# A change to a kernel

A Trainium2 kernel in raw Bass for eight cores. Each change is traced through the code before it is run; then its result is given, and at the end why.

## The inputs

The reference program's inputs, by name, type and shape, before any split over the cores:

~~~text
L0_attn_x: float32 [8, 512, 128]
L0_attn_w_q: float32 [128, 64]
L0_attn_w_k: float32 [128, 64]
L0_attn_w_v1: float32 [128, 64]
L0_attn_w_v2: float32 [64, 128]
L0_ffn_w_gate: int32 [384, 128]
L0_ffn_w_up: int32 [384, 128]
L0_ffn_w_down: int32 [128, 384]
L1_attn_gamma: float32 [128]
L1_attn_beta: float32 [128]
L1_attn_Wq: float32 [128, 1024]
L1_attn_Wv: float32 [128, 1024]
L1_attn_Wr: float32 [128, 1024]
L1_attn_u_bias: float32 [8, 128]
L1_attn_v_bias: float32 [8, 128]
L1_attn_Wout: float32 [1024, 128]
L1_attn_bout: float32 [128]
L1_ffn_w_gate: float32 [352, 128]
L1_ffn_w_up: float32 [352, 128]
L1_ffn_w_down: float32 [128, 352]
L2_attn_w_attn: float32 [128, 384]
L2_attn_w_proj: float32 [128, 128]
L2_attn_embk: float32 [128, 8]
L2_attn_embv: float32 [128, 8]
L2_ffn_w_gate: float32 [352, 128]
L2_ffn_w_up: float32 [352, 128]
L2_ffn_w_down: float32 [128, 352]
L3_attn_Wq_down: float32 [128, 1024]
L3_attn_Wk_down: float32 [128, 1024]
L3_attn_Wv_down: float32 [128, 1024]
L3_attn_Wq_up_c: float32 [64, 4]
L3_attn_Wq_up_e: float32 [64, 4]
L3_attn_Wk_up_c: float32 [64, 4]
L3_attn_Wk_up_e: float32 [64, 4]
L3_attn_Wv_up: float32 [64, 8]
L3_attn_Wc: float32 [128, 128]
L3_ffn_router_w: float32 [128, 8]
L3_ffn_router_b: float32 [8]
L3_ffn_expert_up: float32 [8, 512, 128]
L3_ffn_expert_down: float32 [8, 128, 512]
~~~

## The kernel

This version passes the check below. Parts that the changes do not touch are left out, as marked.

~~~python
from contextlib import ExitStack
import numpy as np
import concourse.bass as bass
from concourse import mybir
F32 = mybir.dt.float32
BF16 = mybir.dt.bfloat16
I32 = mybir.dt.int32
ALU = mybir.AluOpType
ACT = mybir.ActivationFunctionType
AX = mybir.AxisListType
P = 128
D = 128
B, S = 8, 512
NT = S // P
# ... lines 15 to 18 left out
HID4P = HC4 * P
# ... lines 20 to 23 left out
        self.sem, self.step = scope.sem(name), step
    def at(self, n):
        return self.sem, n * self.step
class Slots:
    def __init__(self, scope, name, per):
        self.sem, self.per = scope.sem(name), per
    def at(self, i, n):
        return self.sem, i * self.per + n
class Chain:
    def __init__(self, eng, event):
        self.eng, self.event, self.n = eng, event, 0
    def then(self, instruction):
        self.n += 1
        instruction.then_inc(self.event.sem, 1)
        self.eng.wait_ge(*self.event.at(self.n))
class Scope:
# ... lines 40 to 46 left out
    def sb(self, name, shape, dt=F32):
        return self.stack.enter_context(self.nc.sbuf_tensor(self.prefix + name, shape, dt))
    def ps(self, name, shape, dt=F32):
        return self.stack.enter_context(self.nc.psum_tensor(self.prefix + name, shape, dt))
# ... lines 51 to 57 left out
    def slots(self, name, per):
        return Slots(self, name, per)
def quantise(dve, link, q, src, dst, n):
    nb = n // 16
    blocks = lambda z: z.rearrange("p (b k) -> p b k", k=16)
    each = lambda z: z[:, 0:nb].unsqueeze(2).to_broadcast([P, nb, 16])
    norm, mag, grid, low = q.norm[:, 0:n], q.mag[:, 0:n], q.grid[:, 0:n], q.low[:, 0:n]
    link.then(dve.tensor_reduce(q.peak[:, 0:nb], blocks(src), AX.X, ALU.max, apply_absolute_value=True))
    yield
    link.then(dve.tensor_scalar(q.scale[:, 0:nb], q.peak[:, 0:nb], float(np.float32(1 / 6)), 1e-12, ALU.mult, ALU.max))
    yield
    link.then(dve.reciprocal(q.rscale[:, 0:nb], q.scale[:, 0:nb]))
    yield
    link.then(dve.tensor_tensor(blocks(norm), blocks(src), each(q.rscale), ALU.mult))
    yield
    link.then(dve.tensor_scalar(mag.bitcast(I32), norm.bitcast(I32), 0x7FFFFFFF, None, ALU.bitwise_and))
    yield
    link.then(dve.tensor_scalar(grid, mag, 1.0, None, ALU.max))
    yield
    dve.tensor_scalar(low, mag, 0.25, 0.5, ALU.is_gt, ALU.mult)
    link.then(dve.tensor_tensor(grid.bitcast(I32), grid.bitcast(I32), q.half_step[:, :].to_broadcast([P, n]), ALU.add))
    yield
    link.then(dve.tensor_scalar(grid.bitcast(I32), grid.bitcast(I32), -0x400000, None, ALU.bitwise_and))
    yield
    link.then(dve.scalar_tensor_tensor(grid, mag, 0.75, grid, ALU.is_gt, ALU.mult))
    yield
    link.then(dve.tensor_tensor(grid, grid, low, ALU.max))
    yield
    link.then(dve.scalar_tensor_tensor(grid.bitcast(I32), norm.bitcast(I32), -0x80000000, grid.bitcast(I32), ALU.bitwise_and, ALU.bitwise_or))
    yield
    link.then(dve.tensor_tensor(blocks(dst), blocks(grid), each(q.scale), ALU.mult))
    yield
class QuantBuffers:
    def __init__(self, m, n):
        self.norm, self.mag, self.grid, self.low = [m.sb("q_" + s, [P, n]) for s in ("norm", "mag", "grid", "low")]
        self.half_step = m.sb("q_half_step", [P, 1], I32)
        self.peak, self.scale, self.rscale = [m.sb("q_" + s, [P, n // 16]) for s in ("peak", "scale", "rscale")]
# ... lines 95 to 100 left out
def split3(eng, link, src, parts, rest):
    link.then(eng.tensor_copy(parts[0], src))
    link.then(eng.tensor_tensor(rest, src, parts[0], ALU.subtract))
    link.then(eng.tensor_copy(parts[1], rest))
    link.then(eng.tensor_tensor(parts[2], rest, parts[1], ALU.subtract))
def split_rest(eng, link, src, parts, rest, made):
    link.then(eng.tensor_tensor(rest, src, parts[0], ALU.subtract))
    eng.tensor_copy(parts[1], rest).then_inc(made.sem, 1)
    eng.wait_ge(*made.at(1))
    eng.tensor_tensor(parts[2], rest, parts[1], ALU.subtract).then_inc(made.sem, 1)
def send_parts(eng, dram, parts, made, sem):
    whole = dram[0, :, :]
    for j in range(3):
        dst = bass.AP(whole.tensor, whole.offset + j * HD * HN * S, [[S, HN], [HN * S, HD], [1, S]])
        eng.wait_ge(*made[j])
        eng.dma_start(dst, parts[:, j, :]).then_inc(sem, 16)
def load_terms(eng, dst, dram, groups, sem):
    whole = dram[0, :, :]
    for n, part, step, count in groups:
        src = bass.AP(whole.tensor, whole.offset + part * HD * HN * S, [[step * HD * HN * S, count], [HN * S, HD], [1, HN * S]])
        eng.dma_start(dst[n * HD:(n + count) * HD, :, :].rearrange("r h t -> r (h t)"), src).then_inc(sem, 16)
Q_GROUPS = ((0, 0, 0, 3), (3, 1, 0, 2), (5, 2, 0, 1))
K_GROUPS = ((0, 0, 1, 3), (3, 0, 1, 2), (5, 0, 0, 1))
def ffn_views(rows):
    return rows[:, 0, 0:HID4P], rows[:, 1, 0:HID4P], rows[:, 2, 0:HC4 * D].rearrange("p (c d) -> p c d", c=HC4)
def layers_0_and_1(nc, w, x_in, kept, x_out):
# ... lines 127 to 136 left out
    x_all, x_own, hT_all, hT_first, ln_dram = kept.x_all, kept.x_own, kept.hT_all, kept.hT_first, kept.ln_dram
    x_new = lambda i: x_all[:, i, :, :] if i else x_own[:, :, :]
    with ExitStack() as stack:
# ... lines 140 to 142 left out
        wv1T, wv2, wv = m.sb("wv1T", [KD, P]), m.sb("wv2", [KD, P]), m.sb("wv", [P, P])
        gammaT, betaT = m.sb("gammaT", [P, 1]), m.sb("betaT", [P, 1])
        wint = [m.sb(f"wint{n}", [P, HID], I32) for n in range(3)]
        wg, wu, wd = [m.sb(n, [P, HID]) for n in ("wg", "wu", "wd")]
        half, eps, table_out = m.sb("half", [P, NT]), m.sb("eps", [P, NT]), m.sb("table_out", [P, 1])
# ... lines 148 to 153 stand in the diff
        th, act_in = m.sb("th", [P, 2, S]), m.sb("act_in", [P, 2, S])
        hT = (m.sb("hT", [P, HC, S]), kept.hT)
        low, total, inv = m.sb("low", [P, 2, NT]), m.sb("total", [P, 2, NT]), m.sb("inv", [P, NT])
        prob, probT = m.sb("prob", [P, 3, S]), m.sb("probT", [P, 2, S])
        g_th, g = m.sb("g_th", [P, S]), m.sb("g", [P, 2, S])
        s_out, sg = kept.gates[:, 0, :], kept.gates[:, 1, :]
        ln = m.sb("ln", [P, 2, NT, D])
# ... lines 161 to 171 left out
        wnat1, wnat2 = m.sb("wnat1", [P, 2 * HID4P + HID4]), m.sb("wnat2", [P, 2 * HID4P + HID4])
# ... lines 173 to 175 left out
        wdn = [z.rearrange("p i t d -> p (i t) d") for z in (xn[:, :, :, :], v[:, :, :, :], ln[:, :, :, :])]
        weff = kept.weff
        q4 = QuantBuffers(m, NT * HID4 // 2)
        xn1, xq, xqT = m.sb("xn1", [P, NT * D]), m.sb("xq", [P, NT * D]), m.sb("xqT", [P, S])
        q_all = m.sb("q_all", [P, S, H])
        top, total1, inv1 = [m.sb(n, [P, 2, GROUP]) for n in ("top", "total1", "inv1")]
        mixT = x_all[:, :, :, :].rearrange("p s t d -> p s (t d)")
        hid1 = projected[:, :, :].rearrange("p n t -> p (n t)")[:, 0:NT * HID4]
        hid1T = q_all[:, :, :].rearrange("p t h -> p (t h)")[:, 0:HC4 * S].rearrange("p (c t) -> p c t", c=HC4)
        pY, pF, pG, pU = [m.ps(n, [P, S]) for n in ("pY", "pF", "pG", "pU")]
        pS, pP = m.ps("pS", [P, 2, S]), m.ps("pP", [P, 2, S])
        x_read = [m.sem(f"x_read{s}") for s in range(B)]
        first_loaded, loaded, pool_set = [m.sem(n) for n in ("first_loaded", "loaded", "pool_set")]
# ... lines 189 to 195 stand in the diff
        scored, low_made, exp_made = per("scored", NT), per("low_made", NT), per("exp_made", NT)
# ... lines 197 to 203 stand in the diff
        FFN1_AT = ((0, 1), (2,), (3,))
        query_bank = lambda n: (pU[:, :], pG[:, :], pS[:, 0, :], pS[:, 1, :])[n % 4]
        mix_bank = lambda k: (pP[:, 1, :], pF[:, :])[k % 2]
        weights1_read, ffn1_read, ffn2_read, rows_read, cleared = [m.sem(n) for n in ("weights1_read", "ffn1_read", "ffn2_read", "rows_read", "cleared")]
        ups_read, wdn_read = m.sem("ups_read"), m.sem("wdn_read")
        making_weights2, w2q_made, w2T_ready, w2T_kept = [m.ev(n) for n in ("making_weights2", "w2q_made", "w2T_ready", "w2T_kept")]
        ups_turned, weff_ready, weff_kept = [m.ev(n) for n in ("ups_turned", "weff_ready", "weff_kept")]
        rstd_own, q4_set, xn1_made, making_x, making_weights, xq_made, wq_made = [m.ev(n) for n in ("rstd_own", "q4_set", "xn1_made", "making_x", "making_weights", "xq_made", "wq_made")]
# ... lines 212 to 223 left out
        ffn_weights = lambda layer, wnat: [
            (wnat[:, 0:HID4P].rearrange("p (c d) -> p c d", c=HC4), w[f"L{layer}_wg"].rearrange("(c p) d -> p c d", p=P)),
            (wnat[:, HID4P:2 * HID4P].rearrange("p (c d) -> p c d", c=HC4), w[f"L{layer}_wu"].rearrange("(c p) d -> p c d", p=P)),
            (wnat[:, 2 * HID4P:], w[f"L{layer}_ffn_w_down"])]
        ffn1_weights, ffn2_weights = ffn_weights(1, wnat1), ffn_weights(2, wnat2)
# ... lines 229 to 252 left out
        with nc.Block() as block:
            @block.sync
            def _(sp):
                sp.dma_start(x_all[:, 0, :, :], of_slot(0)).then_inc(x_read[0], 16)
# ... lines 257 to 260 left out
                for s in range(1, B):
                    sp.dma_start(x_all[:, s, :, :], of_slot(s)).then_inc(x_read[s], 16)
                for dst, src in ffn1_weights:
                    sp.dma_start(dst, src).then_inc(ffn1_read, 16)
                for dst, src in ffn2_weights:
                    sp.dma_start(dst, src).then_inc(ffn2_read, 16)
# ... lines 267 to 274 left out
                for s in range(B):
                    sp.wait_ge(*ln_made.at(s, 1))
                    sp.dma_start(ln_rows(s), ln[:, s % 2, :, :]).then_inc(ln_sent[s % 2], 16)
                for sent in ln_sent:
# ... lines 279 to 282 left out
                sp.wait_ge(*lnT_ready.at(B - 1, 1))
# ... lines 284 to 287 left out
            def _(pool):
                pool.memset(half[:, :], -0.5).then_inc(pool_set, 1)
                pool.memset(eps[:, :], EPS).then_inc(pool_set, 1)
                pool.wait_ge(pool_set, 2)
                pool.memset(ones_col[:, :], 1.0).then_inc(q4_set.sem, 1)
                pool.memset(q4.half_step[:, :], 0x1FFFFF).then_inc(q4_set.sem, 1)
                pool.memset(zeros[:, :], 0.0).then_inc(q4_set.sem, 1)
                for up in (upq[:, :, :, :], upk[:, :, :, :], upv[:, :, :]):
# ... lines 296 to 304 stand in the diff
                    pool.tensor_tensor(sg[:, :], s_out[:, :], g[:, i % 2, :], ALU.mult).then_inc(gated.sem, 1)
                    pool.wait_ge(*gated.at(i, 1))
# ... lines 307 to 315 stand in the diff
                        pool.tensor_tensor(rstd1[:, :], rstd1[:, :], half[:, :], ALU.pow).then_inc(rstd_own.sem, 1)
                roots(0)
                for r in ROUNDS:
                    if 0 <= r - 2 < B - 1:
                        gate_and_add(r - 2)
# ... lines 321 to 329 left out
                for k in range(G):
                    pool.wait_ge(*inv1_made.at(k + 1))
                    rows_of = group(prob[:, k % 3, :])
                    pool.tensor_tensor(rows_of, rows_of, inv1[:, k % 2, :].unsqueeze(2).to_broadcast([P, GROUP, P]), ALU.mult).then_inc(normed.sem, 1)
            @block.vector
            def _(dve):
                def centre(i):
                    dve.wait_ge(x_read[i], 16)
                    for t in range(NT):
                        last = dve.bn_stats(stat[:, t, :], x_all[:, i, t, :])
# ... lines 340 to 378 stand in the diff
                        dve.wait_ge(*s_made.at(i - 1, 1))
                    dve.reciprocal(inv[:, :], total[:, i % 2, :]).then_inc(inv_made.sem, 1)
                    dve.wait_ge(*inv_made.at(i, 1))
                    dve.wait_ge(*attended.at(i, NT))
                    if i:
# ... lines 384 to 389 left out
                def add_last(i):
                    dve.wait_ge(*gated.at(i, 1))
                    dve.tensor_tensor(x_new(i), x_all[:, i, :, :], tokens(sg[:, :]), ALU.add).then_inc(x_made.sem, 1)
# ... lines 393 to 399 left out
                    dve.scalar_tensor_tensor(act_in[:, c % 2, :], th[:, c % 2, :], 1.0, pG[:, :], ALU.add, ALU.mult).then_inc(gate_made.sem, 1)
                    dve.wait_ge(*gate_made.at(i, c + 1))
                    if i >= 2:
                        dve.wait_ge(*ffn_ready.at(i - 2, 1))
                    dve.tensor_tensor(hT[i % 2][:, c, :], act_in[:, c % 2, :], pU[:, :], ALU.mult).then_inc(h_made.sem, 1)
# ... lines 405 to 422 stand in the diff
                    by_head = pG[:, 0:HS].rearrange("p (h j) -> p h j", h=H)
                    dve.memset(rel_next[:, :, 0:2], 0.0)
                    dve.tensor_copy(rel_all[:, :, 2 * B], uT[:, :])
                    dve.tensor_copy(rel[:, :, 0:1], by_head[:, :, B - 1:B])
                    dve.tensor_tensor(rel[:, :, 1:B], by_head[:, :, 0:B - 1], is_own[:, :, 1:B], ALU.mult)
# ... lines 428 to 453 left out
                def keep_weights1(n):
                    dve.wait_ge(*w1T_ready.at(n + 1))
                    if n == 0:
                        last = dve.tensor_scalar(wg1[:, :], pS[:, 1, 0:HID4P], 0.5, None, ALU.mult)
                    else:
                        dve.tensor_scalar(wd1[:, 0:2, :], pS[:, 1, 0:2 * D].rearrange("p (c d) -> p c d", c=2), 0.5, None, ALU.mult)
                        last = dve.tensor_scalar(wd1[0:HID4 - 2 * P, 2, :], pS[0:HID4 - 2 * P, 1, 2 * D:3 * D], 0.5, None, ALU.mult)
                    last.then_inc(w1T_kept_dve.sem, 1)
                def drop_late_heads():
                    dve.wait_ge(*pos_spread_dve.at(H // 2))
# ... lines 464 to 477 stand in the diff
                dve.wait_ge(loaded, 16 * len(weights))
                for src, dst, factor in zip(wint, (wg, wu, wd), (0.5, 1.0, 0.5)):
                    last = dve.tensor_scalar(dst[:, :], src[:, :], float(np.float32(1.0 / 127.0)), factor, ALU.mult, ALU.mult)
                last.then_inc(ffn_made.sem, 1)
                for r in ROUNDS:
                    i, a, l = r, r - 1, r - 2
                    front, attends = i < B, 0 <= a < B
                    if attends:
                        lowest(a, 0)
                        lowest(a, 1)
                    if 0 <= l:
                        attention_out(l)
# ... lines 490 to 504 stand in the diff
                            if n > 1:
# ... lines 506 to 516 stand in the diff
                    if attends:
# ... lines 518 to 536 stand in the diff
                    link = Chain(dve, quantising)
                    for part in (hid1[:, 0:NT * HID4 // 2], hid1[:, NT * HID4 // 2:]):
                        yield from quantise(dve, link, q4, part, part, NT * HID4 // 2)
                    dve.sem_inc(hid1_quantised.sem, 1)
                def hidden1(t):
                    dve.wait_ge(*gate1_tanh.at(t + 1))
# ... lines 543 to 546 left out
                    dve.wait_ge(*scored1.at(k + 1))
                    dve.tensor_reduce(top[:, k % 2, :], group(pS[:, k % 2, :]), AX.X, ALU.max, negate=True).then_inc(top_made.sem, 1)
                def inverse(k):
                    dve.wait_ge(*exp1_made.at(k + 1))
                    if k >= 2:
                        dve.wait_ge(*normed.at(k - 1))
# ... lines 553 to 566 stand in the diff
                    quantise_beside1(k, 2)
                    quantise_beside1(k, 2)
                for _ in steps:
                    pass
                g1 = g[:, 0, :]
                dve.wait_ge(*ffn1_tanh.at(1))
# ... lines 573 to 577 left out
                dve.tensor_tensor(x_out[:, :, :], tokens(g1), x_own[:, :, :], ALU.add).then_inc(x1_made.sem, 1)
                dve.wait_ge(*x1_made.at(1))
            @block.scalar
            def _(act):
                def exps(i, t):
# ... lines 583 to 585 left out
                    elif i:
                        act.wait_ge(*probT_ready.at(i - 1, t + 3))
                    n = (t + 1) * P
                    act.activation(prob[:, t % 2, 0:n], pS[:, t % 2, 0:n], ACT.Exp, bias=low[:, i % 2, t:t + 1], scale=-1.0,
                                   accum_out=total[:, i % 2, t:t + 1]).then_inc(exp_made.sem, 1)
                def keep_probT(i, t):
                    act.wait_ge(*probT_ready.at(i, t + 1))
                    if t >= 2:
                        act.wait_ge(*attended.at(i, t - 1))
                    elif i:
                        act.wait_ge(*attended.at(i - 1, t + 3))
                    act.copy(probT[:, t % 2, 0:(t + 1) * P], pP[:, t % 2, 0:(t + 1) * P]).then_inc(probT_kept.sem, 1)
# ... lines 598 to 603 stand in the diff
                def keep_lnT(i):
                    act.wait_ge(*lnT_ready.at(i, 1))
                    spread = hT_all[:, :].rearrange("p (t s) -> p t s", s=B)[:, :, i]
                    if i < 2:
                        act.activation(hT_first[:, i, :], pP[:, 0, :], ACT.Identity, bias=betaT[:, :], scale=gammaT[:, :])
                    act.activation(spread, pP[:, 0, :], ACT.Identity, bias=betaT[:, :], scale=gammaT[:, :]).then_inc(lnT_kept.sem, 1)
# ... lines 610 to 615 left out
                def keep_queries(n):
                    act.wait_ge(*g_kept.at(1))
                    act.wait_ge(*q1_ready.at(n + 1))
                    act.activation(q_all[:, :, n], query_bank(n), ACT.Identity, bias=wqu[:, n:n + 1], scale=C).then_inc(q1_kept_act.sem, 1)
                def spread_positions(heads):
                    act.wait_ge(*pos_biased.at(1))
                    for n in heads:
# ... lines 623 to 628 stand in the diff
                    i, a, l = r, r - 1, r - 2
                    front, attends = i < B, 0 <= a < B
                    if attends:
                        exps(a, 0)
                        exps(a, 1)
                    if front:
# ... lines 635 to 643 left out
                        keep_probT(a, 1)
                    if front:
                        gate(i, 0)
                    if r == B:
                        keep_wqq()
# ... lines 649 to 654 stand in the diff
                        act.wait_ge(*ffn_ready.at(a, 1))
                        if a:
# ... lines 657 to 662 stand in the diff
                        gate(i, 2)
                    if r == B + 1:
                        act.wait_ge(*xqT_ready.at(1))
                        act.copy(xqT[:, :], pS[:, 0, :]).then_inc(xqT_kept.sem, 1)
                        keep_wvo(1)
                        for n in range(0, H, 2):
                            keep_queries(n)
                            if n == 0:
                                act.wait_ge(*w1T_ready.at(2))
                                act.copy(wu1[:, :], pS[:, 0, 0:HID4P]).then_inc(w1T_kept_act.sem, 1)
# ... lines 673 to 686 left out
                def exps1(k):
# ... lines 688 to 692 left out
                    for b in range(GROUP):
                        cut = slice(b * P, (b + 1) * P)
                        last = act.activation(prob[:, k % 3, cut], pS[:, k % 2, cut], ACT.Exp, bias=top[:, k % 2, b:b + 1],
# ... lines 696 to 702 left out
                def keep_layer2(n):
                    act.wait_ge(*w2T_ready.at(n + 1))
                    wg2, wu2, wd2 = kept.ffn2
                    if n < 2:
                        last = act.copy((wg2, wu2)[n], (pG, pU)[n][:, 0:HID4P])
# ... lines 708 to 721 left out
                def keep_mix(k):
                    act.wait_ge(*mixed.at(k + 1))
                    act.activation(mixT[:, :, k * GT:(k + 1) * GT].rearrange("p h t -> p t h"), mix_bank(k).rearrange("p (t h) -> p t h", h=H),
                                   ACT.Identity, bias=betaT[:, :], scale=gammaT[:, :]).then_inc(mix_kept.sem, 1)
# ... lines 726 to 749 left out
            def _(pe):
                def scores(i, t):
                    if t >= 2:
                        pe.wait_ge(*exp_made.at(i, t - 1))
                    elif i:
# ... lines 755 to 759 left out
                def turn(i, t):
# ... lines 761 to 763 left out
                    elif t == 0 and i >= 2:
                        pe.wait_ge(*lnT_kept.at(i - 2, 1))
                    elif t == 1 and i + 1 < B:
                        pe.wait_ge(*xT_kept.at(i + 1, 1))
                    elif i:
# ... lines 769 to 772 left out
                def turn_ln(i):
                    pe.wait_ge(*ln_made.at(i, 1))
# ... lines 775 to 778 left out
                    for t in range(NT):
                        last = pe.transpose(pP[:, 0, t * P:(t + 1) * P], ln[:, i % 2, t, :], ident[:, :])
                    last.then_inc(lnT_ready.sem, 1)
                def turn_x(i):
                    pe.wait_ge(*xn_made.at(i, 1))
                    if i >= 2:
                        pe.wait_ge(*probT_kept.at(i - 2, NT))
                    elif i:
                        pe.wait_ge(*xT_kept.at(i - 1, 1))
                    for t in range(NT):
                        last = pe.transpose(pP[:, 1, t * P:(t + 1) * P], xn[:, i % 2, t, :], ident[:, :])
                    last.then_inc(xT_ready.sem, 1)
# ... lines 791 to 853 left out
                def queries(n):
                    if n >= 4:
                        pe.wait_ge(*(q1_kept_dve if n % 2 else q1_kept_act).at(n // 2 - 1))
                    elif n >= 2:
                        pe.wait_ge(*(w1T_kept_act.at(1) if n == 2 else w1T_kept_dve.at(2)))
                    elif n:
# ... lines 860 to 869 left out
                def turn_weights(n):
                    if n == 0:
                        pe.wait_ge(*wq_made.at(1))
                    elif n == 1:
# ... lines 874 to 876 left out
                    for c in range(HC4):
                        rows_of = P if n < 2 else min(P, HID4 - c * P)
                        last = pe.transpose(pS[0:rows_of, (n + 1) % 2, c * P:(c + 1) * P], wnat1[:, n * HID4P + c * P:n * HID4P + c * P + rows_of], ident[:, :])
# ... lines 880 to 960 left out
                def gate_up1(t):
# ... lines 962 to 964 left out
                    elif t == 3:
# ... lines 966 to 1005 left out
                def turn_layer2(n):
                    if n == 0:
                        pe.wait_ge(*hid1_made.at(NT))
                        pe.wait_ge(*w2q_made.at(1))
                    elif n == 2:
                        pe.wait_ge(*w2T_kept.at(1))
                    for c in range(HC4):
                        rows_of = P if n < 2 else min(P, HID4 - c * P)
                        last = pe.transpose((pG, pU, pG)[n][0:rows_of, c * P:(c + 1) * P], wnat2[:, n * HID4P + c * P:n * HID4P + c * P + rows_of], ident[:, :])
# ... lines 1015 to 1070 left out
def layer2(nc, w, kept, x_in, x_out):
# ... lines 1072 to 1079 left out
    with ExitStack() as stack:
# ... lines 1081 to 1094 left out
        q4 = QuantBuffers(m, NT * HID4 // 2)
# ... lines 1096 to 1098 left out
        stat, mv, rstd = m.sb("stat", [P, NT, 6]), m.sb("mv", [P, NT, 2]), m.sb("rstd", [P, NT])
        xn, xnT = m.sb("xn", [P, NT, D]), m.sb("xnT", [P, S])
# ... lines 1101 to 1134 left out
        stats_made = m.ev("stats_made")
        quantising = m.ev("quantising")
        centred, rstd_made, xn_made = m.ev("centred"), m.ev("rstd_made"), m.ev("xn_made")
        xT_ready, xT_kept = m.ev("xT_ready"), m.ev("xT_kept")
# ... lines 1139 to 1192 left out
        with nc.Block() as block:
            @block.sync
            def _(sp):
# ... lines 1196 to 1244 left out
            def _(pool):
                pool.memset(half[:, :], -0.5).then_inc(pool_set, 1)
                pool.memset(eps[:, :], EPS).then_inc(pool_set, 1)
                pool.memset(q4.half_step[:, :], 0x1FFFFF).then_inc(pool_set, 1)
# ... lines 1249 to 1252 left out
                pool.wait_ge(*centred.at(1))
                pool.tensor_tensor(rstd[:, :], mv[:, :, 1], eps[:, :], ALU.add).then_inc(rstd_made.sem, 1)
                pool.wait_ge(*rstd_made.at(1))
                pool.tensor_tensor(rstd[:, :], rstd[:, :], half[:, :], ALU.pow).then_inc(rstd_made.sem, 1)
# ... lines 1257 to 1260 left out
                link = Chain(pool, made_places)
                link.then(pool.tensor_scalar(minus_last[:, :], last_k[:, :], -1.0, None, ALU.mult))
                link.then(pool.tensor_tensor(place_k[:, :], place_last[:, :].to_broadcast([HD, R]), place_k[:, :], ALU.subtract))
                link.then(pool.tensor_tensor(place_v[:, :], place_v[:, :], every_last_v[:, :], ALU.subtract))
                split3(pool, link, place_k[:, :], [z[:, :] for z in place_p], place_rest[:, :])
                for n, (_, j) in enumerate(TERMS):
# ... lines 1267 to 1269 left out
            def _(dve):
                dve.wait_ge(pool_set, 3)
                def normalise():
                    for t in range(NT):
                        last = dve.bn_stats(stat[:, t, :], x_in[:, t, :])
                    last.then_inc(stats_made.sem, 1)
                    dve.wait_ge(*stats_made.at(1))
                    for t in range(NT):
                        last = dve.bn_aggr(mv[:, t, :], stat[:, t, :])
                    last.then_inc(centred.sem, 1)
                    dve.wait_ge(*rstd_made.at(2))
                    for t in range(NT):
                        last = dve.tensor_scalar(xn[:, t, :], x_in[:, t, :], mv[:, t, 0:1], rstd[:, t:t + 1], ALU.subtract, ALU.mult)
                    last.then_inc(xn_made.sem, 1)
                    dve.wait_ge(*xn_made.at(1))
                normalise()
                for _ in quantise(dve, Chain(dve, quantising), q4, xn[:, :, :].rearrange("p t d -> p (t d)"), xq[:, :], NT * D):
                    pass
                dve.sem_inc(xq_made.sem, 1)
                link = Chain(dve, chain)
# ... lines 1290 to 1305 left out
                def quantise_hidden():
                    for part in (hid[:, 0:NT * HID4 // 2], hid[:, NT * HID4 // 2:]):
                        yield from quantise(dve, link, q4, part, part, NT * HID4 // 2)
                steps = quantise_hidden()
# ... lines 1310 to 1328 left out
                for n in range(ITEMS + 3):
# ... lines 1330 to 1333 left out
                    if n % 2 == 1 and NORM_FROM * NT <= n < NORM_AT * NT:
                        next(steps, None)
                    if n == NORM_AT * NT:
                        for _ in steps:
                            pass
                        dve.sem_inc(hid_quantised.sem, 1)
                for _ in steps:
                    pass
# ... lines 1342 to 1359 left out
            def _(act):
                act.wait_ge(*xT_ready.at(1))
# ... lines 1362 to 1371 left out
                act.activation(kf[:, :], pS[:, 2, :], ACT.Identity, bias=minus_last[:, :], scale=-float(np.float32(HD ** -0.5))).then_inc(k_kept.sem, 1)
# ... lines 1373 to 1386 left out
                for t in range(NT):
# ... lines 1388 to 1392 left out
                    act.activation(th[:, t % 2, :], gate_bank(t)[:, 0:HID4], ACT.Tanh, scale=0.5).then_inc(gate_tanh.sem, 1)
                def exps(n):
# ... lines 1395 to 1401 left out
                    act.activation(prob[:, h % 3, at_prob(n):at_prob(n) + k_of(n)], pS[:, n % SB, 0:k_of(n)], ACT.Exp, bias=low[:, n:n + 1], scale=-1.0,
# ... lines 1403 to 1418 left out
                def gate():
                    act.wait_ge(*ffn_ready.at(1))
                    act.activation(g_th[:, :, :], pA[:, :].rearrange("p (t d) -> p t d", t=NT), ACT.Tanh, scale=0.5).then_inc(g_tanh.sem, 1)
# ... lines 1422 to 1435 left out
            def _(pe):
                for _ in range(WARMING):
                    pe.matmul(pY[:, 0:HID4P], wg[:, 0:P], wu[:, :], start=True, stop=True)
                pe.wait_ge(first_loaded, 16 * len(first_weights))
                pe.wait_ge(*xn_made.at(1))
                for t in range(NT):
                    last = pe.transpose(pS[:, 0, t * P:(t + 1) * P], xn[:, t, :], ident[:, :])
                last.then_inc(xT_ready.sem, 1)
# ... lines 1444 to 1471 left out
                for t in range(NT):
# ... lines 1473 to 1476 left out
                    elif t == 2:
                        pe.wait_ge(*k_kept.at(1))
                        pe.wait_ge(*v_kept.at(1))
                    elif t == NT - 1:
# ... lines 1481 to 1571 left out
def layer3(nc, w, kept, x_in, x_out, result, result_sent):
    PIECES = 3
    with ExitStack() as stack:
# ... lines 1575 to 1583 left out
        stat, mv, rstd = m.sb("stat", [P, NT, 6]), m.sb("mv", [P, NT, 2]), m.sb("rstd", [P, NT])
        xn, xnT = m.sb("xn", [P, NT, D]), m.sb("xnT", [P, S])
# ... lines 1586 to 1608 left out
        stats_made = m.ev("stats_made")
        centred, rstd_made, xn_made = m.ev("centred"), m.ev("rstd_made"), m.ev("xn_made")
        xT_ready, xT_kept = m.ev("xT_ready"), m.ev("xT_kept")
# ... lines 1612 to 1644 left out
        with nc.Block() as block:
            @block.sync
            def _(sp):
# ... lines 1648 to 1666 left out
            def _(pool):
# ... lines 1668 to 1672 left out
                def roots():
                    pool.wait_ge(*centred.at(1))
                    pool.tensor_tensor(rstd[:, :], mv[:, :, 1], eps[:, :], ALU.add).then_inc(rstd_made.sem, 1)
                    pool.wait_ge(*rstd_made.at(1))
                    pool.tensor_tensor(rstd[:, :], rstd[:, :], half[:, :], ALU.pow).then_inc(rstd_made.sem, 1)
# ... lines 1678 to 1684 left out
            def _(dve):
                def normalise():
                    for t in range(NT):
                        last = dve.bn_stats(stat[:, t, :], x_in[:, t, :])
                    last.then_inc(stats_made.sem, 1)
                    dve.wait_ge(*stats_made.at(1))
                    for t in range(NT):
                        last = dve.bn_aggr(mv[:, t, :], stat[:, t, :])
                    last.then_inc(centred.sem, 1)
                    dve.wait_ge(*rstd_made.at(2))
                    for t in range(NT):
                        last = dve.tensor_scalar(xn[:, t, :], x_in[:, t, :], mv[:, t, 0:1], rstd[:, t:t + 1], ALU.subtract, ALU.mult)
                    last.then_inc(xn_made.sem, 1)
                normalise()
                link = Chain(dve, chain)
# ... lines 1700 to 1733 left out
                def add_expert(e):
# ... lines 1735 to 1737 left out
                    for t in range(NT):
                        part, share = down_bank(e)[:, t * D:(t + 1) * D], comb[:, t, e:e + 1]
                        if e == 0:
                            last = dve.tensor_scalar(acc[:, t, :], part, share, None, ALU.mult)
                        else:
                            last = dve.scalar_tensor_tensor(acc[:, t, :], part, share, acc[:, t, :], ALU.mult, ALU.add)
                    last.then_inc(added.sem, 1)
                dve.wait_ge(pool_set, 4)
                for kind, n, part in plan:
# ... lines 1747 to 1751 left out
                    if kind == "turn_low":
                        dve.wait_ge(*lowT_ready.at(1))
                        split3(dve, link, X[5][0:ITEMS, 0:P], [z[:, :] for z in lowp], rest_low[:, :])
                        dve.sem_inc(low_split.sem, 1)
                    if kind == "down" and part == NT - 1:
# ... lines 1757 to 1787 left out
            def _(act):
                act.wait_ge(*xT_ready.at(1))
# ... lines 1790 to 1793 left out
                for t in range(NT):
                    last = act.activation(lg[:, t, :], lg_sum[:, t, :], ACT.Exp, bias=ltop[:, t:t + 1], accum_out=lsum[:, t:t + 1])
# ... lines 1796 to 1814 left out
                for h in range(HN):
# ... lines 1816 to 1819 left out
                    for piece in range(PIECES):
                        act.wait_ge(*scored_by_key.at(PIECES * h + piece + 1))
                        width = S if piece < 2 else 2 * P
                        act.activation(probT[:, h % 3, piece * S:piece * S + width], X[h % 2 * PIECES + piece][:, 0:width], ACT.Exp, scale=-1.0).then_inc(exp_made.sem, 1)
                keep_half(1)
                act.wait_ge(*added.at(E))
                act.activation(g_th[:, :, :], acc[:, :, :], ACT.Tanh, scale=0.5).then_inc(g_tanh.sem, 1)
            @block.tensor
            def _(pe):
                for _ in range(WARMING - 1):
                    pe.matmul(X[4], weff[:, 4, :], weff[:, 0:4, :].rearrange("p n d -> p (n d)"), start=True, stop=True)
                pe.wait_ge(first_loaded, 16)
                pe.wait_ge(*xn_made.at(1))
                for t in range(NT):
                    last = pe.transpose(X[2][:, t * P:(t + 1) * P], xn[:, t, :], ident[:, :])
                last.then_inc(xT_ready.sem, 1)
# ... lines 1836 to 1845 left out
                def scores(n):
# ... lines 1847 to 1849 left out
                    elif n == 0:
# ... lines 1851 to 1853 left out
                    elif n == 1:
# ... lines 1855 to 1858 left out
                def up(e, c):
# ... lines 1860 to 1862 left out
                    elif n == 0:
                        pe.wait_ge(*turned.at(1))
                    elif n == 2:
# ... lines 1866 to 1882 left out
                for kind, n, part in plan:
                    if kind == "score":
                        scores(n)
                    if kind == "up":
                        up(n, part)
                    if kind == "down":
                        down(n, part)
# ... lines 1890 to 1932 left out
def host_arrays(inputs):
# ... lines 1934 to 1937 left out
    pad = lambda z: np.concatenate([z, np.zeros((HID4P - HID4, D), z.dtype)])
# ... lines 1939 to 2003 left out
class Kept:
    def __init__(self, nc, stack, early):
        sb = lambda until, name, shape: until.enter_context(nc.sbuf_tensor(name, shape, F32))
# ... lines 2007 to 2013 left out
        self.x_all = sb(early, "x_all", [P, B, NT, D])
        self.x_own = sb(early, "x_own", [P, NT, D])
        self.hT_all, self.hT_first = sb(early, "hT_all", [P, S * B]), sb(early, "hT_first", [P, 2, S])
        self.ln_dram = nc.dram_tensor("ln_rows", (S * B, D), F32).ap()
    def for_layer3(self, nc, stack):
        sb = lambda until, name, shape: until.enter_context(nc.sbuf_tensor(name, shape, F32))
# ... lines 2020 to 2032 left out
def kernel(**inputs):
    import concourse.bacc as bacc
    from concourse.bass_utils import run_bass_kernel_spmd
# ... lines 2036 to 2039 left out
    w = {name: nc.dram_tensor(name, z.shape, mybir.dt.from_np(z.dtype), kind="ExternalInput").ap() for name, z in arrays[0].items()}
# ... lines 2041 to 2044 left out
~~~

## The check

Each version is built for the chip and then run in the instruction-level simulator with its race detector on. The run must end, and the outputs must be finite and agree with the reference within bounds. A version can fail by a data race, a semaphore race, a deadlock, NaN or inf, wrong values, a read of memory that it has not written, or a refusal by the build. The simulator fills memory that was never written with NaN and refuses most reads of bytes that still belong to an earlier tile.

## Change 1, to the kernel above

~~~diff
--- before.py
+++ after.py
@@ -148,6 +148,7 @@
         stat, mv, rstd = m.sb("stat", [P, NT, 6]), m.sb("mv", [P, NT, 2]), m.sb("rstd", [P, NT])
         stat1, mv1, rstd1 = m.sb("stat1", [P, NT, 6]), m.sb("mv1", [P, NT, 2]), m.sb("rstd1", [P, NT])
         rstd12 = m.sb("rstd12", [P, NT])
+        shift, shift12 = m.sb("shift", [P, NT]), m.sb("shift12", [P, NT])
         xn, projected = m.sb("xn", [P, 2, NT, D]), m.sb("projected", [P, 4, S])
         xnT, qT = projected[:, 0:2, :], projected[:, 2:4, :]
         v = m.sb("v", [P, 2, NT, D])
@@ -189,7 +190,7 @@
         products_ready, products_kept, ffn_made = [m.ev(n) for n in ("products_ready", "products_kept", "ffn_made")]
         ln_sent = [m.sem(f"ln_sent{n}") for n in range(2)]
         per = lambda name, n: m.slots(name, n)
-        stats_made, centred, rstd_made, xn_made = per("stats_made", 1), per("centred", 1), per("rstd_made", 2), per("xn_made", 1)
+        stats_made, centred, rstd_made, xn_made = per("stats_made", 1), per("centred", 1), per("rstd_made", 3), per("xn_made", 1)
         xT_ready, xT_kept = per("xT_ready", 1), per("xT_kept", 1)
         q_ready, q_kept, v_ready, v_kept = per("q_ready", 1), per("q_kept", 1), per("v_ready", 1), per("v_kept", 1)
         gu_ready, gate_tanh, gate_made, h_made = [per(n, HC) for n in ("gu_ready", "gate_tanh", "gate_made", "h_made")]
@@ -197,7 +198,7 @@
         probT_ready, probT_kept, attended = per("probT_ready", NT), per("probT_kept", NT), per("attended", NT)
         ffn_ready, ffn_tanh, g_made = per("ffn_ready", 1), per("ffn_tanh", 1), per("g_made", 1)
         inv_made, s_made, gated, x_made = per("inv_made", 1), per("s_made", 1), per("gated", 1), per("x_made", 1)
-        stats1_made, centred1, rstd1_made, ln_made = per("stats1_made", 1), per("centred1", 1), per("rstd1_made", 2), per("ln_made", 1)
+        stats1_made, centred1, rstd1_made, ln_made = per("stats1_made", 1), per("centred1", 1), per("rstd1_made", 3), per("ln_made", 1)
         lnT_ready, lnT_kept = per("lnT_ready", 1), per("lnT_kept", 1)
         pT, pO = pP[:, 0, :], pY
         ffn1_banks = ((pG, pU), (pT, pP[:, 1, :]), (pF, pY), (pG, pU))
@@ -296,9 +297,13 @@
                     pool.memset(up, 0.0).then_inc(q4_set.sem, 1)
                 def roots(i):
                     pool.wait_ge(*centred.at(i, 1))
+                    if i:
+                        pool.wait_ge(*xn_made.at(i - 1, 1))
                     pool.tensor_tensor(rstd[:, :], mv[:, :, 1], eps[:, :], ALU.add).then_inc(rstd_made.sem, 1)
                     pool.wait_ge(*rstd_made.at(i, 1))
                     pool.tensor_tensor(rstd[:, :], rstd[:, :], half[:, :], ALU.pow).then_inc(rstd_made.sem, 1)
+                    pool.wait_ge(*rstd_made.at(i, 2))
+                    pool.scalar_tensor_tensor(shift[:, :], mv[:, :, 0], -1.0, rstd[:, :], ALU.mult, ALU.mult).then_inc(rstd_made.sem, 1)
                 def gate_and_add(i):
                     pool.wait_ge(*s_made.at(i, 1))
                     pool.wait_ge(*g_made.at(i, 1))
@@ -307,9 +312,13 @@
                     pool.tensor_tensor(x_new(i), x_all[:, i, :, :], tokens(sg[:, :]), ALU.add).then_inc(x_made.sem, 1)
                 def roots_twice(i):
                     pool.wait_ge(*centred1.at(i, 1))
+                    if i:
+                        pool.wait_ge(*ln_made.at(i - 1, 1))
                     pool.tensor_scalar(rstd12[:, :], mv1[:, :, 1], 1 + EPS, EPS ** 2, ALU.mult, ALU.add).then_inc(rstd1_made.sem, 1)
                     pool.wait_ge(*rstd1_made.at(i, 1))
                     pool.tensor_tensor(rstd12[:, :], rstd12[:, :], half[:, :], ALU.pow).then_inc(rstd1_made.sem, 1)
+                    pool.wait_ge(*rstd1_made.at(i, 2))
+                    pool.scalar_tensor_tensor(shift12[:, :], mv1[:, :, 0], -1.0, rstd12[:, :], ALU.mult, ALU.mult).then_inc(rstd1_made.sem, 1)
                     if i == 0:
                         pool.tensor_tensor(rstd1[:, :], mv1[:, :, 1], eps[:, :], ALU.add).then_inc(rstd_own.sem, 1)
                         pool.wait_ge(*rstd_own.at(1))
@@ -340,39 +349,34 @@
                     last.then_inc(stats_made.sem, 1)
                     dve.wait_ge(*stats_made.at(i, 1))
                     if i:
-                        dve.wait_ge(*rstd_made.at(i - 1, 2))
+                        dve.wait_ge(*rstd_made.at(i - 1, 3))
                     for t in range(NT):
                         last = dve.bn_aggr(mv[:, t, :], stat[:, t, :])
                     last.then_inc(centred.sem, 1)
-                def normalise(i):
-                    dve.wait_ge(*rstd_made.at(i, 2))
-                    if i >= 2:
-                        dve.wait_ge(*xT_ready.at(i - 2, 1))
-                    for t in range(NT):
-                        last = dve.tensor_scalar(xn[:, i % 2, t, :], x_all[:, i, t, :], mv[:, t, 0:1], rstd[:, t:t + 1], ALU.subtract, ALU.mult)
-                    last.then_inc(xn_made.sem, 1)
                 def centre_again(i):
                     dve.wait_ge(*x_made.at(i, 1))
                     for t in range(NT):
                         last = dve.bn_stats(stat1[:, t, :], x_new(i)[:, t, :])
                     last.then_inc(stats1_made.sem, 1)
                     dve.wait_ge(*stats1_made.at(i, 1))
+                    if i:
+                        dve.wait_ge(*rstd1_made.at(i - 1, 3))
                     for t in range(NT):
                         last = dve.bn_aggr(mv1[:, t, :], stat1[:, t, :])
                     last.then_inc(centred1.sem, 1)
-                def normalise_twice(i):
+                def normalise_own():
+                    dve.wait_ge(*rstd_own.at(2))
+                    for t in range(NT):
+                        last = dve.tensor_scalar(xn1[:, t * D:(t + 1) * D], x_own[:, t, :], mv1[:, t, 0:1], rstd1[:, t:t + 1], ALU.subtract, ALU.mult)
+                    last.then_inc(xn1_made.sem, 1)
+                def normalise_last(i):
                     dve.wait_ge(*rstd1_made.at(i, 2))
-                    if i >= 2:
-                        dve.wait_ge(ln_sent[i % 2], 16 * (i // 2))
-                        dve.wait_ge(*lnT_ready.at(i - 2, 1))
+                    dve.wait_ge(ln_sent[i % 2], 16 * (i // 2))
+                    dve.wait_ge(*lnT_ready.at(i - 2, 1))
+                    dve.wait_ge(*ln_made.at(i - 1, 1))
                     for t in range(NT):
                         last = dve.tensor_scalar(ln[:, i % 2, t, :], x_new(i)[:, t, :], mv1[:, t, 0:1], rstd12[:, t:t + 1], ALU.subtract, ALU.mult)
                     last.then_inc(ln_made.sem, 1)
-                    if i == 0:
-                        dve.wait_ge(*rstd_own.at(2))
-                        for t in range(NT):
-                            last = dve.tensor_scalar(xn1[:, t * D:(t + 1) * D], x_own[:, t, :], mv1[:, t, 0:1], rstd1[:, t:t + 1], ALU.subtract, ALU.mult)
-                        last.then_inc(xn1_made.sem, 1)
                 def attention_out(i):
                     dve.wait_ge(*exp_made.at(i, NT))
                     if i:
@@ -405,18 +409,21 @@
                 def lowest(i, t):
                     dve.wait_ge(*scored.at(i, t + 1))
                     dve.tensor_reduce(low[:, i % 2, t:t + 1], pS[:, t % 2, 0:(t + 1) * P], AX.X, ALU.min).then_inc(low_made.sem, 1)
+                def quantise_weights(wnat, making, made):
+                    link = Chain(dve, making)
+                    for part in (wnat[:, 0:HID4P + HID4P // 2], wnat[:, HID4P + HID4P // 2:]):
+                        yield from quantise(dve, link, q4, part, part, part.shape[1])
+                    dve.sem_inc(made.sem, 1)
                 def quantise_inputs():
                     dve.wait_ge(*q4_set.at(2))
-                    for wnat, read, count, making, made in ((wnat1, ffn1_read, len(ffn1_weights), making_weights, wq_made),
-                                                            (wnat2, ffn2_read, len(ffn2_weights), making_weights2, w2q_made)):
-                        dve.wait_ge(read, 16 * count)
-                        link = Chain(dve, making)
-                        for part in (wnat[:, 0:HID4P + HID4P // 2], wnat[:, HID4P + HID4P // 2:]):
-                            yield from quantise(dve, link, q4, part, part, part.shape[1])
-                        dve.sem_inc(made.sem, 1)
+                    dve.wait_ge(ffn1_read, 16 * len(ffn1_weights))
+                    yield from quantise_weights(wnat1, making_weights, wq_made)
                     dve.wait_ge(*xn1_made.at(1))
                     yield from quantise(dve, Chain(dve, making_x), q4, xn1[:, :], xq[:, :], NT * D)
                     dve.sem_inc(xq_made.sem, 1)
+                def quantise_layer2():
+                    dve.wait_ge(ffn2_read, 16 * len(ffn2_weights))
+                    yield from quantise_weights(wnat2, making_weights2, w2q_made)
                 def relative_rows():
                     dve.wait_ge(weights1_read, 16 * len(weights1))
                     dve.wait_ge(*rel_ready.at(1))
@@ -464,14 +471,15 @@
                     dve.wait_ge(*pos_spread_act.at(H // 2))
                     first = pos[0:HS, 0:BT, :].rearrange("k t h -> k (t h)")
                     dve.tensor_tensor(first, first, late[:, :], ALU.mult).then_inc(pos_made.sem, 1)
-                steps = quantise_inputs()
+                steps, steps2 = quantise_inputs(), quantise_layer2()
                 def quantise_beside(r, n):
-                    if 2 <= r < B:
-                        for _ in range(n):
+                    for _ in range(n):
+                        if 2 <= r < B:
                             next(steps, None)
+                        elif r >= B:
+                            next(steps2, None)
                 dve.wait_ge(pool_set, 2)
                 centre(0)
-                normalise(0)
                 dve.wait_ge(*products_ready.at(1))
                 dve.tensor_copy(wv[:, :], pY[:, 0:D])
                 dve.tensor_scalar(wqk[:, :], pY[:, D:2 * D], -float(KD) ** -0.5, None, ALU.mult).then_inc(products_kept.sem, 1)
@@ -490,15 +498,13 @@
                     if r == B:
                         relative_rows()
                     if r == B + 1:
-                        for _ in steps:
-                            pass
                         gate_last(l)
                         keep_relative()
                         add_last(l)
                         centre_again(l)
                         keep_positions()
                         keep_weights1(0)
-                        normalise_twice(l)
+                        normalise_last(l)
                         keep_weights1(2)
                         for n in (1, 3, 5):
                             keep_queries(n)
@@ -506,11 +512,13 @@
                                 spread_positions(range(n - 3, n - 1))
                     if i + 1 < B:
                         centre(i + 1)
-                    quantise_beside(r, 2)
+                    quantise_beside(r, 1)
                     if attends:
                         lowest(a, 2)
                     if 0 <= l < B - 1:
                         centre_again(l)
+                    if l == 0:
+                        normalise_own()
                     if front:
                         hidden(i, 0)
                     quantise_beside(r, 2)
@@ -518,19 +526,15 @@
                         lowest(a, 3)
                     if r == B:
                         keep_wqq()
-                    if i + 1 < B:
-                        normalise(i + 1)
                     quantise_beside(r, 2)
                     if front:
                         hidden(i, 1)
-                    if 0 <= l < B - 1:
-                        normalise_twice(l)
                     quantise_beside(r, 2)
                     if attends:
                         gate_out(a)
                     if front:
                         hidden(i, 2)
-                    quantise_beside(r, 2)
+                    quantise_beside(r, 1)
                 keep_queries(7)
                 drop_late_heads()
                 def quantise_hidden():
@@ -553,14 +557,16 @@
                     dve.reciprocal(inv1[:, k % 2, :], total1[:, k % 2, :]).then_inc(inv1_made.sem, 1)
                 steps = quantise_hidden()
                 def quantise_beside1(k, n):
-                    for _ in range(n if k >= 3 else 0):
-                        next(steps, None)
+                    for _ in range(n):
+                        next(steps if k >= 3 else steps2, None)
                 for k in range(G + 3):
                     if k < G:
                         highest(k)
                     for t in FFN1_AT[k] if k < len(FFN1_AT) else ():
                         hidden1(t)
                     if k == 3:
+                        for _ in steps2:
+                            pass
                         dve.wait_ge(*hid1_made.at(NT))
                     if 0 <= k - 1 < G:
                         inverse(k - 1)
@@ -598,6 +604,21 @@
                 def gate(i, c):
                     act.wait_ge(*gu_ready.at(i, c + 1))
                     act.activation(th[:, c % 2, :], pG[:, :], ACT.Tanh).then_inc(gate_tanh.sem, 1)
+                def normalise(i):
+                    act.wait_ge(*rstd_made.at(i, 3))
+                    if i >= 2:
+                        act.wait_ge(*xT_ready.at(i - 2, 1))
+                    for t in range(NT):
+                        last = act.activation(xn[:, i % 2, t, :], x_all[:, i, t, :], ACT.Identity, bias=shift[:, t:t + 1], scale=rstd[:, t:t + 1])
+                    last.then_inc(xn_made.sem, 1)
+                def normalise_twice(i):
+                    act.wait_ge(*rstd1_made.at(i, 3))
+                    if i >= 2:
+                        act.wait_ge(ln_sent[i % 2], 16 * (i // 2))
+                        act.wait_ge(*lnT_ready.at(i - 2, 1))
+                    for t in range(NT):
+                        last = act.activation(ln[:, i % 2, t, :], x_new(i)[:, t, :], ACT.Identity, bias=shift12[:, t:t + 1], scale=rstd12[:, t:t + 1])
+                    last.then_inc(ln_made.sem, 1)
                 def keep_xT(i):
                     act.wait_ge(*xT_ready.at(i, 1))
                     act.copy(xnT[:, i % 2, :], pP[:, 1, :]).then_inc(xT_kept.sem, 1)
@@ -623,6 +644,7 @@
                         act.activation(pos[0:HS, :, n], pos_all[:, :], ACT.Copy, scale=own_head[:, n:n + 1]).then_inc(pos_spread_act.sem, 1)
                 act.wait_ge(pool_set, 2)
                 act.activation(table_out[:, :], half[:, 0:1], ACT.Tanh)
+                normalise(0)
                 keep_xT(0)
                 act.wait_ge(loaded, 16 * len(weights))
                 for r in ROUNDS:
@@ -649,6 +671,8 @@
                     if attends:
                         exps(a, 3)
                         keep_probT(a, 2)
+                    if i + 1 < B:
+                        normalise(i + 1)
                     if front:
                         gate(i, 1)
                     if attends:
@@ -657,6 +681,8 @@
                             act.wait_ge(*g_made.at(a - 1, 1))
                         act.activation(g_th[:, :], pF[:, :], ACT.Tanh).then_inc(ffn_tanh.sem, 1)
                         keep_probT(a, 3)
+                    if 0 <= l < B - 1:
+                        normalise_twice(l)
                     if r == B:
                         keep_wvo(0)
                     if front:
~~~

### Trace

**Step 1, the hunks in order.**
- New [P, NT] tiles `shift` and `shift12`, 16 bytes per partition each.
- `rstd_made` and `rstd1_made` go from 2 to 3 increments per slot.
- Pool `roots`: adds a wait on `xn_made.at(i-1,1)`, a wait for its own second increment, and a third instruction writing `shift`.
- Pool `roots_twice`: the same with `ln_made.at(i-1,1)` and `shift12`.
- DVE: `centre` waits for 3. `normalise` is removed. `centre_again` gains a wait on `rstd1_made.at(i-1,3)`. `normalise_twice` splits into `normalise_own` (`xn1`) and `normalise_last` (slot 7).
- Quantising: `wnat2` moves to its own generator `steps2`.
- DVE rounds: counts become 1,2,2,2,1 and the drain at B+1 goes. The layer-1 loop advances `steps2` for k < 3 and drains it at k = 3.
- ACT: gains `normalise` and `normalise_twice`, called before the loop, before `gate(i, 1)`, and after `keep_probT(a, 3)`.

**Step 2, `rstd`, `shift` and `mv`.** Slot 0: DVE `bn_aggr` raises `centred` to 1. Pool adds (1), waits 1, pow (2), waits 2, writes `shift` (3). ACT waits 3 and writes `xn[:, 0]`, so `xn_made` is 1. Slot 1: Pool waits `centred` 2 and `xn_made` 1 before overwriting `rstd`. DVE waits `rstd_made` 3 before overwriting `mv`. Slot 7: Pool waits `xn_made` 7, ACT waits 24. ACT does not read `mv` directly, so the third Pool increment covers its last reader. Both reuses are held.

**Step 3, `xn` and `x_all`.** ACT writing `xn[:, i % 2]` waits `xT_ready.at(i-2,1)`, the PE reader. Its read of `x_all[:, i]` follows `x_read[i]` through `centred` and `rstd_made`. Could Pool's write of `x_new(i)` overtake that read? It needs `g_made.at(i,1)`, which comes from `ffn_ready`, from `hT`, and ultimately from the transposed `xn`. Ordered.

**Step 4, `mv1`, `rstd12`, `ln`.** `centre_again(i)` waits for `rstd1_made` 3i before `bn_aggr`. `normalise_own` reads `mv1` for slot 0 on DVE, whose queue is strict FIFO, before `centre_again(1)` overwrites it. `rstd1` is ordered by `rstd_own.at(2)`. Pool overwrites `rstd12` and `shift12` only after `ln_made.at(i-1,1)`.
Slot 7 is written by DVE. It waits `rstd1_made` 23, `ln_sent[1]` 48 (slots 1, 3, 5), `lnT_ready` 6 and `ln_made` 7. Are two engines incrementing `ln_made` a semaphore race? ACT gives increments 1 to 7, and DVE waits for 7 before giving the eighth. No other increment can meet slot 7's wait. Pool's 24th `rstd1_made` only follows a read of `rstd12`, and DVE also only reads it.

**Step 5, own-engine increments.** Could slot i+1's first increment be confused with slot i's third? Pool waits for `xn_made` or `ln_made` of slot i, and ACT gave that only after seeing the third. Closed.

**Step 6, deadlock around `normalise(i + 1)` on ACT.** It now sits after `exps(a, 3)`, `keep_probT(a, 2)` and `gate(i, 0)`. Could PE already be standing in `turn_x(i + 1)`? For argument r+1 >= 2, `turn_x` waits `probT_kept.at(r-1, NT)`, that is `keep_probT(a, 3)`. ACT issues that after `gate(i, 1)`. Hence PE must place `turn_x` after `turn(a, 3)` and `gate_up` for c = 1 already. The PE round body is left out, but if it is one loop, round 0 has the same order. Pool needs `centred` from `centre(i + 1)`, which DVE issues before `lowest(a, 2)`, and `xn_made` of slot i, from ACT's previous round. No cycle appears.

**Step 7, deadlock around `normalise_twice(l)` on ACT.** It waits `rstd1_made.at(l,3)`. DVE issues `centre_again(l)` before `hidden(i, 0)`, so ahead of what ACT has already passed. Pool's `gate_and_add(l)` needs `g_made` from the previous round and `s_made` from early in this one. PE: `turn(a, 0)` waits `lnT_kept.at(a-2,1)`, slot r-3, so PE first needs `lnT_kept` of slot l in round r+1. The exact PE line is left out. DVE `gate_out(a)` waits `ffn_tanh`, which ACT gives before `normalise_twice`. `normalise_own` in round 2 waits only for Pool, which needs `centred1` 1 and, for `roots(3)`, `xn_made` 3 from ACT's round 1. Live.

**Step 8, the generators.** `quantise` yields 12 times. `quantise_inputs` yields 24 + 12 = 36, and call 37 raises `xq_made`. Rounds 2 to 7 give 6 × 8 = 48 calls, so it ends in round 6 and the removed drain is not needed. `xn1_made` is awaited at call 25, in round 5, and was raised in round 2.
`steps2` needs 25 calls. Rounds 8 and 9 give 16. The two printed calls of `quantise_beside1(k, 2)` give 4 per k: 24 after k = 1, and the 25th at k = 2.
Does `turn_layer2(0)`, waiting `w2q_made`, block PE before the scores that `highest(3)` awaits? `w2q_made` is raised in k = 2, before `highest(3)`, so even that PE order does not lock.
`q4` is shared, but `steps` ends before round 8, and `quantise_hidden` starts at k = 3 after the drain. Every chain waits for its last instruction, so the scratch is never in two uses. The order is closed by `for _ in steps2: pass`.

**Step 9, operands.** ACT takes [P, 1] fp32 scale and bias from SBUF, as `keep_lnT` does. Pool's `scalar_tensor_tensor` has an immediate, SBUF fp32 inputs with a step of 2 in `mv[:, :, 0]`, and the matching shape [P, 4]. No PSUM is touched. The Trainium skill does not say that this Pool form is refused. It is the least supported new instruction. The Trainium skill page "ScalarE: Activation LUTs" gives the affine as one fused multiply-add with one rounding.

**Step 10, values.** x·rstd + (−mean·rstd) equals (x − mean)·rstd up to fp32 rounding. `xn1`, which is quantised, keeps its old formula. Small changes in `ln` may flip a rare later 4-bit rounding; the effect should be slight.

**Step 11, aliases.** `wdn` reuses `xn`, `v` and `ln`; its loads' waits are partly left out, but PE and DMA readers of the new ACT writes come after those writes. `keep_mix` overwrites `x_all` from ACT, after ACT's own reads, which its wait for `mixed` covers. DVE's slot-7 read is tied to `ln_made` 8, which `turn_ln(7)` needs.

**Step 12, weighing.** No fault found. The riskiest access is Pool's reuse of `rstd` and `shift` under ACT's reads, closed by `pool.wait_ge(*xn_made.at(i - 1, 1))`. What remains is the hidden PE order and the legality of the Pool instruction. The forecast is a pass.

Verdict before the run: it passes the check (chance of passing: 81 in 100).

### Result

The version was refused by the build.

~~~text
ValueError: I-154: Engine Pool is invalid for TensorScalarPtr instruction. Must be DVE. A scalar_tensor_tensor runs only on the Vector engine (DVE), and the compiler refuses the program. Use nc.vector.scalar_tensor_tensor
  line 2055, in build: layers_0_and_1(nc, w, w["x0"], kept, kept.x_after_1)
  line 288, in layers_0_and_1: @block.gpsimd
  line 326, in _: roots(0)
  line 306, in roots: pool.scalar_tensor_tensor(shift[:, :], mv[:, :, 0], -1.0, rstd[:, :], ALU.mult, ALU.mult).then_inc(rstd_made.sem, 1)
~~~

## Trying a fix

Message I-154 says that `scalar_tensor_tensor` runs only on the Vector engine. Change 1 added `pool.scalar_tensor_tensor(shift[:, :], ...)` to `roots`, and the build stops there at the first call, `roots(0)`. The same form stands in `roots_twice` for `shift12` and would be refused next. The form is printed elsewhere only on DVE. A repair has to give ACT the same bias, minus mean times `rstd`, from forms that Pool already runs: a `tensor_tensor` product as increment 3, a wait for it, then a `tensor_scalar` by -1.0 as increment 4. Each slot thus holds four, and ACT has to wait for the fourth. The DVE waits stay: the product is the last reader of `mv` or `mv1`, and `pow` remains increment 2. Keeping this on Pool adds no cross-engine wait.

~~~diff
--- before.py
+++ after.py
@@ -191,5 +191,5 @@
         ln_sent = [m.sem(f"ln_sent{n}") for n in range(2)]
         per = lambda name, n: m.slots(name, n)
-        stats_made, centred, rstd_made, xn_made = per("stats_made", 1), per("centred", 1), per("rstd_made", 3), per("xn_made", 1)
+        stats_made, centred, rstd_made, xn_made = per("stats_made", 1), per("centred", 1), per("rstd_made", 4), per("xn_made", 1)
         xT_ready, xT_kept = per("xT_ready", 1), per("xT_kept", 1)
         q_ready, q_kept, v_ready, v_kept = per("q_ready", 1), per("q_kept", 1), per("v_ready", 1), per("v_kept", 1)
@@ -199,5 +199,5 @@
         ffn_ready, ffn_tanh, g_made = per("ffn_ready", 1), per("ffn_tanh", 1), per("g_made", 1)
         inv_made, s_made, gated, x_made = per("inv_made", 1), per("s_made", 1), per("gated", 1), per("x_made", 1)
-        stats1_made, centred1, rstd1_made, ln_made = per("stats1_made", 1), per("centred1", 1), per("rstd1_made", 3), per("ln_made", 1)
+        stats1_made, centred1, rstd1_made, ln_made = per("stats1_made", 1), per("centred1", 1), per("rstd1_made", 4), per("ln_made", 1)
         lnT_ready, lnT_kept = per("lnT_ready", 1), per("lnT_kept", 1)
         pT, pO = pP[:, 0, :], pY
@@ -304,5 +304,7 @@
                     pool.tensor_tensor(rstd[:, :], rstd[:, :], half[:, :], ALU.pow).then_inc(rstd_made.sem, 1)
                     pool.wait_ge(*rstd_made.at(i, 2))
-                    pool.scalar_tensor_tensor(shift[:, :], mv[:, :, 0], -1.0, rstd[:, :], ALU.mult, ALU.mult).then_inc(rstd_made.sem, 1)
+                    pool.tensor_tensor(shift[:, :], mv[:, :, 0], rstd[:, :], ALU.mult).then_inc(rstd_made.sem, 1)
+                    pool.wait_ge(*rstd_made.at(i, 3))
+                    pool.tensor_scalar(shift[:, :], shift[:, :], -1.0, None, ALU.mult).then_inc(rstd_made.sem, 1)
                 def gate_and_add(i):
                     pool.wait_ge(*s_made.at(i, 1))
@@ -319,5 +321,7 @@
                     pool.tensor_tensor(rstd12[:, :], rstd12[:, :], half[:, :], ALU.pow).then_inc(rstd1_made.sem, 1)
                     pool.wait_ge(*rstd1_made.at(i, 2))
-                    pool.scalar_tensor_tensor(shift12[:, :], mv1[:, :, 0], -1.0, rstd12[:, :], ALU.mult, ALU.mult).then_inc(rstd1_made.sem, 1)
+                    pool.tensor_tensor(shift12[:, :], mv1[:, :, 0], rstd12[:, :], ALU.mult).then_inc(rstd1_made.sem, 1)
+                    pool.wait_ge(*rstd1_made.at(i, 3))
+                    pool.tensor_scalar(shift12[:, :], shift12[:, :], -1.0, None, ALU.mult).then_inc(rstd1_made.sem, 1)
                     if i == 0:
                         pool.tensor_tensor(rstd1[:, :], mv1[:, :, 1], eps[:, :], ALU.add).then_inc(rstd_own.sem, 1)
@@ -606,5 +610,5 @@
                     act.activation(th[:, c % 2, :], pG[:, :], ACT.Tanh).then_inc(gate_tanh.sem, 1)
                 def normalise(i):
-                    act.wait_ge(*rstd_made.at(i, 3))
+                    act.wait_ge(*rstd_made.at(i, 4))
                     if i >= 2:
                         act.wait_ge(*xT_ready.at(i - 2, 1))
@@ -613,5 +617,5 @@
                     last.then_inc(xn_made.sem, 1)
                 def normalise_twice(i):
-                    act.wait_ge(*rstd1_made.at(i, 3))
+                    act.wait_ge(*rstd1_made.at(i, 4))
                     if i >= 2:
                         act.wait_ge(ln_sent[i % 2], 16 * (i // 2))
~~~

Both refused calls are gone, and `tensor_tensor` and `tensor_scalar` stand on Pool elsewhere. With four increments a slot, slot 7 ends at 32. ACT's waits cover the negation, and `xn_made` or `ln_made` still holds the next overwrite. The fourth increment follows Pool's wait for the third, so the DVE waits for 3 and 2 meet no unordered count. No tile is added. The remaining risk is a fault the build refusal hid, most likely in the left-out PE or Pool order; a pass is likelier. Chance of passing: 73 in 100.

The patched version failed with a data race.

~~~text
RaceCondition: Single-core race (core 0)
WRITE(a_stat) without proper synchronization with prior op READ(a_stat) which is DVE instruction #5, but this WRITE is only synchronized with DVE instructions through #4.
Prior Instruction I-359 : DVE BNStatsAggregate wait:S[a_stats_made]>=1 out=[dt.float32@a_mv_set:[[8, 128], [1, 2]]] in=[dt.float32@a_stat_set:[[24, 128], [1, 6]]] 
Current Instruction I-371 : DVE BNStats wait:S[a_x_read1]>=16 out=[dt.float32@a_stat_set:[[24, 128], [1, 6]]] in=[dt.float32@x_all_set+512:[[4096, 128], [1, 128]]] 
~~~

### A second try, on top of the first

The first fault is gone: the build accepts the Pool forms, and a race that the refusal hid now shows. DVE instruction #5 is the first `bn_aggr` of `centre(0)`, which reads `stat[:, 0, :]`. The current write is the first `bn_stats` of `centre(1)` into the same bytes. DVE's latest own wait is `stats_made` at 1, which covers #1 to #4 only. Before change 1, `normalise(0)` stood between them on DVE, and its wait for `rstd_made` followed `centred`. Moving it to ACT removed that order; the `rstd_made` wait in `centre` comes after `bn_stats`. A repair has to wait for `centred` of slot i - 1 before that write. In `centre_again`, `stat1` is already covered: `normalise_own` waits for `rstd_own`, and later slots have `gate_made` or `inv_made` waits between them.

~~~diff
--- before.py
+++ after.py
@@ -349,4 +349,6 @@
                 def centre(i):
                     dve.wait_ge(x_read[i], 16)
+                    if i:
+                        dve.wait_ge(*centred.at(i - 1, 1))
                     for t in range(NT):
                         last = dve.bn_stats(stat[:, t, :], x_all[:, i, t, :])
~~~

The wait for `centred` at i covers all four `bn_aggr` reads of the previous slot before `stat` is rewritten. DVE issued that increment itself earlier, so no cycle can form, and the next `centred` increment follows the wait. The overwrite of `mv` keeps its `rstd_made` wait, and `stats1_made` covers the DVE reads of `mv1`. What remains is another order that the moved normalisation supplied, or a left-out PE or Pool line. A pass is likelier. Chance of passing: 72 in 100.

The patched version passed the check.

The run confirms that the Pool split builds and that the wait on `centred` removes the race on `stat`; the patched version was not run on a chip. Both faults are cured for the check, and the normalisation stays on ACT. The price is one more Pool instruction and wait per slot in each of `roots` and `roots_twice`, and one DVE wait in `centre` for each slot after the first. The first try called the product the last reader of `mv1`, which does not hold for slots 0 and 7. In slot 0 Pool's sum into `rstd1` and DVE's `normalise_own` read `mv1` later, and DVE's waits for `rstd_own` and for `stats1_made` of slot 1 cover those reads. In slot 7 `normalise_last` reads it too, with no wait for the product, but no later slot overwrites it. `stat1` kept no explicit wait of its own, and the pass agrees that other DVE waits cover it.

## Why change 1 failed

The rule for the refusal comes from the message alone: a `scalar_tensor_tensor` is an instruction of the Vector engine, whatever its operands, memories and semaphores. The two refused lines are new with the change; before it, Pool issued only forms that it has.

The second rule comes from the race detector. A later DVE write over bytes that an earlier DVE instruction reads needs a DVE wait that covers that read, or an explicit drain; issue order on DVE does not satisfy it. Before the change, the wait of the DVE `normalise` supplied that order for `stat`.

On a chip. The build refuses this version, so no program exists and nothing reaches a chip.

The trace in hindsight. The forecast was wrong. Step 9 stood at the deciding line, called it "the least supported new instruction", and let it stand; step 12 still listed its legality as a remaining risk, yet forecast a pass. It checked operands and shape, but not whether the opcode exists on Pool. Every other printed `scalar_tensor_tensor` is issued by `dve`. Printed Pool compute is `memset`, `tensor_tensor`, `tensor_scalar` and, through `split3(pool, ...)`, `tensor_copy`, so this opcode was new to that engine in the printed code. That should have lowered the confidence, though the rule itself is stated only by the message.

Steps 2 and 3 followed `mv`, `rstd`, `shift` and `xn`, but no step followed `stat`. The removed DVE `normalise` carried `dve.wait_ge(*rstd_made.at(i, 2))`, which also put `centred` of slot i before `bn_stats` of slot i+1. Step 4 gave the strict FIFO of DVE as the order between the reads of `mv1` in `normalise_own` and its overwrite in `centre_again(1)`; that reason is not enough, and the DVE wait for `stats1_made` of slot 1 is what covers them. Step 12, "No fault found", was false on both counts. The first try did not look for `stat` either, and its run showed the race. The patched version adds `dve.wait_ge(*centred.at(i - 1, 1))`. The counts of step 8 hold on recount.

To carry over. When a change moves arithmetic to another engine, check each opcode against that engine as well as its operands; here a `scalar_tensor_tensor` on Pool is refused where `tensor_tensor` and `tensor_scalar` are accepted. When a block leaves an engine, list every buffer its waits protected, including scratch such as `stat`.
